# A change to a kernel

A Trainium2 kernel in raw Bass. Each change is traced through the code before it is run; then its result is given, and at the end why.

## The inputs

From the reference program:

~~~python
kernel_name = 'mk_cond_seq_d4_seqx_r8_0c1cfa'
~~~

The reference program's inputs, by name, type and shape:

~~~text
x: float32 [2, 512, 128]
cond_1024: float32 [2, 128]
fside_1x1xSxS_0: float32 [1, 1, 512, 512]
L0_cond_norm_g: float32 [128]
L0_cond_norm_b: float32 [128]
L0_cond_Wq: float32 [128, 128]
L0_cond_bq: float32 [128]
L0_cond_Wk: float32 [128, 128]
L0_cond_bk: float32 [128]
L0_cond_Wv: float32 [128, 128]
L0_cond_bv: float32 [128]
L0_cond_emb_W: float32 [128, 256]
L0_cond_emb_b: float32 [256]
L0_cond_sn_g: float32 [128]
L0_cond_sn_b: float32 [128]
L0_cond_out_W: float32 [128, 128]
L0_cond_out_b: float32 [128]
L1_cond_ada_w: float32 [128, 768]
L1_cond_ada_b: float32 [768]
L1_cond_ssm_w1: float32 [128, 128]
L1_cond_ssm_b1: float32 [128]
L1_cond_ssm_w2: float32 [128, 128]
L1_cond_ssm_b2: float32 [128]
L1_cond_ff_w1: float32 [128, 256]
L1_cond_ff_b1: float32 [256]
L1_cond_ff_w2: float32 [256, 128]
L1_cond_ff_b2: float32 [128]
L2_cond_norm1_g: float32 [128]
L2_cond_norm1_b: float32 [128]
L2_cond_Wq: float32 [128, 128]
L2_cond_Wk: float32 [128, 128]
L2_cond_Wv: float32 [128, 128]
L2_cond_Wo: float32 [128, 128]
L2_cond_norm2_g: float32 [128]
L2_cond_norm2_b: float32 [128]
L2_cond_W1: float32 [128, 512]
L2_cond_W2: float32 [512, 128]
L2_cond_ada_W: float32 [128, 768]
L2_cond_ada_b: float32 [768]
L3_cond_qkv_w: float32 [384, 128]
L3_cond_q_bias: float32 [128]
L3_cond_v_bias: float32 [128]
L3_cond_scale_mul: float32 [1, 16, 1, 1]
L3_cond_proj_w: float32 [128, 128]
L3_cond_proj_b: float32 [128]
L3_cond_fc1_w: float32 [512, 128]
L3_cond_fc1_b: float32 [512]
L3_cond_fc2_w: float32 [128, 512]
L3_cond_fc2_b: float32 [128]
L3_cond_ada_w: float32 [768, 128]
L3_cond_ada_b: float32 [768]
~~~

## The kernel

This version passes the check below. Parts that the changes do not touch are left out, as marked.

~~~python
from contextlib import ExitStack
import numpy as np
import concourse.bass as bass
from concourse import mybir
ALU = mybir.AluOpType
ACT = mybir.ActivationFunctionType
AX = mybir.AxisListType
F32 = mybir.dt.float32
F32R = mybir.dt.float32r
P = 128
B, T, H, DH = 2, 512, 16, 8
TT = T // P
HG = 4
NG = B * H // HG
NE = NG * HG * TT
GB = H // HG
SP = 32
ROLES = 4
SHIFT_ROLE = 3
RING = 3
LN_SCALE, ROOT_LN_SCALE = 2.0 ** 16, 2.0 ** 8
WARM = (8, 0, 4)
NPROB = 16
BOUND, BIAS_RANGE = 60.0, 80.0
BANKS = 3
LAG = 26
LN_EPS = [1e-5, 1e-5, 1e-6, 1e-6, 1e-5, 1e-5, 1e-6, 1e-6]
NLN = len(LN_EPS)
LN_STATE = [0, None, 1, 2, 3, 4, 5, 6]
SHIFTED = (0, 4, 6)
NMOD = 20
NUP = 7
NO_BIAS = (3, 4)
W_LOADS = [
    [("ones", 128), ("center", 128), ("cond", 2), ("scales", 16), ("vec", 100)],
    [("mod0", 256), ("ident", 128), ("blocks", 128), ("l0_q", 128),
     ("l0_k", 128), ("l0_v", 128), ("l0_bq", 128), ("l0_bv", 128), ("l0_o", 128)],
    [("mod", 18 * 128), ("l1_a", 128), ("l1_b", 128), ("l1_c", 256), ("l1_d", 256)],
    [("cos", 512), ("sin", 512), ("qcos", 512), ("qsin", 512), ("l2_q", 128), ("l2_qr", 128), ("l2_k", 128),
     ("l2_kr", 128), ("l2_v", 128), ("l2_o", 512), ("sumsel", HG), ("sumwide", 128), ("l2_a", 512), ("l2_b", 512)],
    [("l3_q", 128), ("l3_k", 128), ("l3_v", 128), ("l3_bv", 128), ("l3_o", 512), ("l3_a", 512), ("l3_b", 512)],
]
NHID = 11
VEC = {}
_at = 0
for _name, _n in [("modb", NMOD), ("g", 2 * NLN), ("b", 2 * NLN), ("outb", 2 * NUP), ("eps", NLN), ("bk", 1),
                  ("hidden", NHID), ("l3_bq", 1), ("scale", 1)]:
    VEC[_name] = _at
    _at += _n
NVEC = 100
MLPS = [
    (2, 1, "l1_a", "l1_b", 0, ACT.Gelu, 1),
    (3, 2, "l1_c", "l1_d", 1, ACT.Gelu_apprx_tanh, 2),
    (5, 4, "l2_a", "l2_b", 3, ACT.Gelu, 4),
    (7, 4, "l3_a", "l3_b", 7, ACT.Gelu_apprx_tanh, 6),
]
MLPS_BLOCKS = {m[2]: m[1] for m in MLPS}
def build(nc, xT, loads, bias_q, bias_k, rows_q, rows_k, out):
    ctx = ExitStack()
    with ctx:
        def sb(name, shape, dt=F32):
            return ctx.enter_context(nc.sbuf_tensor(name, shape, dt))
        def sem(name):
            return ctx.enter_context(nc.semaphore(name))
        wt, load_of = {}, {}
        tiles = []
        for n, cols in enumerate(W_LOADS):
            tile = sb(f"weights{n}", [P, sum(c for _, c in cols)])
            tiles.append(tile)
            at = 0
            for name, c in cols:
                wt[name] = tile[:, at:at + c]
                load_of[name] = n
                at += c
        vec = wt["vec"]
        ones, center_w, ident, blocks, sumsel = wt["ones"], wt["center"], wt["ident"], wt["blocks"], wt["sumsel"]
        state = [sb(f"state{k}", [P, B, T]) for k in range(2)]
        state_b = sb("state_b", [P, B, T])
        xc = sb("xc", [P, B, T])
        sq = sb("sq", [P, B, T])
        lnv = sb("lnv", [P, B, T])
        rstd = sb("rstd", [P, B, T])
        xn = sb("xn", [P, B, T])
        xm = sb("xm", [P, B, T])
        hid = sb("hid", [P, 4, B, T])
        silc = sb("silc", [P, 2])
        mods = sb("mods", [P, NMOD, B])
        scale1 = sb("scale1", [P, NLN - 1, B])
        ln_a = sb("ln_a", [P, NLN, B])
        ln_t = sb("ln_t", [P, NLN - 1, B])
        ln_b = sb("ln_b", [P, NLN, B])
        hid_b = sb("hid_b", [P, NHID, B])
        gate = sb("gate", [P, NUP, B])
        gate_b = sb("gate_b", [P, NUP, B])
        qs = sb("qs", [P, B, T])
        qd = hid[:, 0]
        qe = hid[:, 1]
        qp = hid[:, 2]
        qmx = sb("qmx", [P, B, TT * H])
        qsum = sb("qsum", [P, B, TT * H])
        kmx = sb("kmx", [P, B, 4])
        ke = hid[:, 3]
        ktok = lnv
        vtok = sq
        qT = rstd
        ysb = qs
        silh = xc
        qh = [hid[:, t].bitcast(F32R) for t in range(2)]
        ql = [hid[:, 2 + t].bitcast(F32R) for t in range(2)]
        vx = sb("vx", [P, NG, TT, HG, SP])
        qg = [sb(f"qg{u}", [P, T], F32R) for u in range(RING)]
        kg = [sb(f"kg{u}", [P, HG, T], F32R) for u in range(RING)]
        diag = sb("diag", [P, T])
        mx = [sb(f"mx{u}", [P, TT * HG]) for u in range(2)]
        nmx = [sb(f"nmx{u}", [P, TT, 2, HG], F32R) for u in range(2)]
        mrow = [sb(f"mrow{u}", [HG * 2, T], F32R) for u in range(2)]
        prob = [sb(f"prob{n}", [P, 2, T]) for n in range(NPROB // 2)]
        osb = [sb(f"osb{u}", [P, T]) for u in range(2)]
        inv = [sb(f"inv{u}", [P, TT * HG]) for u in range(2)]
        onorm = hid[:, :, :, :].rearrange("p a b t -> p (a b) t")
        junk = [sb(f"junk{n}", [P, T]) for n in range(2)]
        ctxm = junk[0][:, 0:B * P].rearrange("p (b n) -> p b n", b=B)
        bq_sb = wt["mod"][:, 0:TT * T].rearrange("p (q n) -> p q n", q=TT)
        bk_all = sb("bias_k", [P, TT, T])
        bk_sb = [bk_all[:, t, :] for t in range(TT)]
        qmul = sb("qmul", [P, 3])
        warm = sb("warm", [P, T], mybir.dt.bfloat16)
        flag = sb("flag", [1, 1], mybir.dt.int32)
        smax = sb("smax", [1, 3])
        bmax = sb("bmax", [P, TT])
        bmin = sb("bmin", [P, TT])
        brange = sb("brange", [P, TT])
        over = sb("over", [P, 1])
        over_all = sb("over_all", [P, 1])
        scratch = {(a, t): nc.dram_tensor(f"split_{t}{a}", [NG * HG * DH, ROLES, T], F32).ap()
                   for a in range(2) for t in "qk"}
        ps = ctx.enter_context(nc.psum_tensor("ps", [P, 8, T], F32))
        ld_x = [sem(f"ld_x{b}") for b in range(B)]
        ld_w = [sem(f"ld_w{n}") for n in range(len(W_LOADS))]
        ld_bq, ld_bk = sem("ld_bias_q"), sem("ld_bias_k")
        s_silc, s_modmm, s_mod, s_modok = sem("silu_cond"), sem("mod_products"), sem("mod_steps"), sem("mods_ready")
        s_x, s_xb = sem("x_ready"), sem("x_plus_bias")
        s_xc, s_sq, s_var, s_lnv, s_rstd, s_xnn, s_ln = (
            sem(n) for n in ("ln_centered", "ln_square", "ln_var", "ln_log", "ln_rstd", "ln_scaled", "ln_out"))
        s_hbmm, s_hb = sem("hidden_bias_products"), sem("hidden_bias")
        s_m1, s_hid, s_m2 = sem("mlp_first"), sem("mlp_hidden"), sem("mlp_second")
        s_q0, s_k0, s_v0 = sem("l0_q"), sem("l0_k"), sem("l0_v")
        s_qstep, s_qd, s_qe, s_qp = sem("l0_q_steps"), sem("l0_q_shifted"), sem("l0_q_exp"), sem("l0_q_probs")
        s_kstep, s_kb, s_ke = sem("l0_k_steps"), sem("l0_k_shift"), sem("l0_k_exp")
        s_vtok, s_ktT, s_ktok, s_ctx, s_ctxm, s_qTp, s_qT, s_y, s_ysb, s_silh, s_o0 = (
            sem(n) for n in ("l0_v_ready", "l0_k_turned", "l0_k_tokens", "l0_ctx", "l0_ctx_ready", "l0_q_turned",
                             "l0_q_features", "l0_y", "l0_y_ready", "l0_silu", "l0_out"))
        s_rows = sem("rows_written")
        s_warm = sem("warm_zeros")
        s_ones, s_qmul = sem("ones_rows"), sem("scale_clipped")
        att = []
        for a in range(3):
            att.append({n: sem(f"{n}{a}") for n in (
                "stage0", "stage1", "stage2", "b_raw", "b_exp", "pv", "o_copied", "o_spread",
                "o_norm") + (("bias_exp", "dv_biased", "gp_biased", "o_sum", "o_inv") if a == 2 else
                             ("mrow_in0", "mrow_in1", "a_score", "a_max", "nm_hi", "nm_lo", "m_turned", "m_row", "o_log", "o_rec"))})
            if a == 1:
                att[a]["b_score"] = sem("b_score1")
            if a < 2:
                att[a] |= {n: sem(f"{n}{a}") for n in (
                    "qkv", "rot", "qsum", "hi", "lo", "split_w0", "split_w1", "split_w2", "v_mm", "v_ready", "proj", "t1", "t2", "qf",
                    "nrm", "q_scale", "ln")}
        BOUNDED = 2
        s_flag0, s_over, s_flag, s_bmax, s_bshift, s_bdiag, s_bspread, s_bks = (
            sem(n) for n in ("flag_steps", "over_bounds_summed", "flag", "bias_max", "bias_shifted", "bias_diag",
                             "bias_shift_spread", "bias_k_shifted"))
        s_out = sem("out_written")
        def w(name, a=0, n=P):
            return wt[name][:, a:a + n]
        def prob_of(e):
            return prob[e % NPROB // 2][:, e % 2, :]
        def out_bank(v, i):
            return 6 + i % 2 if v == BOUNDED else 6
        def turn_bank(v, i):
            return 6 + i % 2 if v == BOUNDED else 7
        def v1(name, k=0):
            return vec[:, VEC[name] + k:VEC[name] + k + 1]
        def x_ready(eng, k, b):
            if k == 0:
                eng.wait_ge(ld_x[b], 16)
            else:
                eng.wait_ge(s_x, 2 * (k - 1) + b + 1)
        def loaded(eng, name):
            eng.wait_ge(ld_w[load_of[name]], 16)
        def nth(n, b):
            return 2 * n + b + 1
        def by_bound(eng, program):
            eng.wait_ge(s_flag, 1)
            unbounded = eng.value_load(flag[0:1, 0:1], min_val=0, max_val=1)
            with eng.If(unbounded == 0):
                program(BOUNDED)
            with eng.Else():
                program(1)
        mlp_base, at = [], 0
        for m in MLPS:
            mlp_base.append(at)
            at += 2 * m[1]
        up_of_mlp = {m[6]: n for n, m in enumerate(MLPS)}
        block = ctx.enter_context(nc.Block())
        @block.sync
        def _(sp):
            sp.dma_start(state[0][:, 0, :], xT[:, 0, :]).then_inc(ld_x[0], 16)
            sp.dma_start(tiles[0][:], loads[0]).then_inc(ld_w[0], 16)
            sp.dma_start(state[0][:, 1, :], xT[:, 1, :]).then_inc(ld_x[1], 16)
            for n in range(1, len(W_LOADS)):
                sp.dma_start(tiles[n][:], loads[n]).then_inc(ld_w[n], 16)
            sp.dma_start(bk_all[:], bias_k).then_inc(ld_bk, 16)
            sp.wait_ge(s_modmm, 1)
            sp.dma_start(bq_sb, bias_q).then_inc(ld_bq, 16)
            for a in range(2):
                for t, rows in (("q", rows_q), ("k", rows_k)):
                    sp.dma_start(scratch[a, t][:, SHIFT_ROLE, :], rows).then_inc(s_rows, 16)
            for a in range(2):
                s = att[a]
                def send(piece):
                    b, rows = ((0, slice(0, SP)), (0, slice(SP, P)), (1, slice(0, P)))[piece]
                    count = rows.stop - rows.start
                    done = att[a][f"split_w{piece}"]
                    for t in range(2):
                        dst = scratch[a, "qk"[t]][b * P + rows.start:b * P + rows.stop]
                        sp.wait_ge(att[a]["hi"], 2 * b + t + 1)
                        sp.dma_start((dst[:, 0:2, :], dst[:, 0:3:2, :])[t],
                                     qh[t][rows, b, :].bitcast(F32).unsqueeze(1).to_broadcast([count, 2, T])).then_inc(done, 16)
                        sp.wait_ge(att[a]["lo"], 2 * b + t + 1)
                        sp.dma_start(dst[:, 2 - t, :], ql[t][rows, b, :].bitcast(F32)).then_inc(done, 16)
                def groups(v):
                    s = att[v]
                    def stage(i):
                        if i >= RING:
                            sp.wait_ge(s["b_raw"], 16 * (i - RING + 1))
                        if i in (0, 1, GB):
                            sp.wait_ge(att[a][f"split_w{(0, 1, GB).index(i)}"], 16 * 4)
                        done = s[f"stage{i % RING}"]
                        sp.dma_start(qg[i % RING][:].bitcast(F32),
                                     scratch[a, "q"][i * SP:(i + 1) * SP].rearrange("d r n -> (d r) n")).then_inc(done, 16)
                        for j in range(HG):
                            rows = slice(SP * j, SP * (j + 1))
                            sp.dma_start(kg[i % RING][rows, j, :].bitcast(F32), scratch[a, "k"][(i * HG + j) * DH:(i * HG + j + 1) * DH].rearrange("d r n -> (d r) n")
                                         ).then_inc(done, 16)
                    def stage_m(i):
                        sp.wait_ge(s["m_row"], i + 1)
                        for t in range(2):
                            sp.dma_start(qg[i % RING][SHIFT_ROLE + ROLES * t::SP, :].bitcast(F32),
                                         mrow[i % 2][t * HG:(t + 1) * HG, :].bitcast(F32)).then_inc(s[f"mrow_in{i % 2}"], 16)
# ... lines 250 to 272 left out
        def _(pe):
            mm = nc.tensor.matmul
            def keep_warm(count, bank):
                for _ in range(count):
                    mm(ps[:, bank, :], warm[:, 0:P], warm[:], start=True, stop=True)
            def center(n, b):
                if LN_STATE[n] is None:
                    pe.wait_ge(s_ysb, b + 1)
                    src = ysb
                else:
                    x_ready(pe, LN_STATE[n], b)
                    src = state[LN_STATE[n] % 2]
                mm(ps[:, b, :], center_w, src[:, b, :], start=True, stop=True).then_inc(s_xc, 1)
            def variance(n, b):
                pe.wait_ge(s_sq, nth(n, b))
                mm(ps[:, 2 + b, :], ones, sq[:, b, :], start=True, stop=True).then_inc(s_var, 1)
            def norm(n):
                for b in range(B):
                    center(n, b)
                for b in range(B):
                    variance(n, b)
            def mlp_first(m, b, j):
                n, nb, w1 = MLPS[m][0:3]
                c = b * nb + j
                if j == 0:
                    pe.wait_ge(s_ln, nth(n, b))
                if c >= 4:
                    pe.wait_ge(s_hid, mlp_base[m] + c - 3)
                mm(ps[:, 4 + c % 4, :], w(w1, j * P), xm[:, b, :], start=True, stop=True).then_inc(s_m1, 1)
            def mlp_second(m):
                _, nb, _, w2, _, _, _ = MLPS[m]
                def term(b, j):
                    pe.wait_ge(s_hid, mlp_base[m] + b * nb + j + 1)
                    return mm(ps[:, b, :], w(w2, j * P), hid[:, j, b, :], start=(j == 0), stop=(j == nb - 1))
                return term
            def branch_and_norm(terms, term, done, n, following=None):
                for j in range(terms):
                    last = term(0, j)
                last.then_inc(done, 1)
                for j in range(terms):
                    if j == 1 and n is not None:
                        center(n, 0)
                    if j == 2 and n is not None:
                        variance(n, 0)
                    last = term(1, j)
                last.then_inc(done, 1)
                if n is None:
                    return
                if terms == 1:
                    center(n, 0)
                if terms == 2:
                    variance(n, 0)
                center(n, 1)
                if terms == 1:
                    variance(n, 0)
                if following is not None:
                    mlp_first(following, 0, 0)
                variance(n, 1)
            def mlp(m, n, begun=0, following=None):
                nb = MLPS[m][1]
                for c in range(begun, 2 * nb):
                    mlp_first(m, c // nb, c % nb)
                branch_and_norm(nb, mlp_second(m), s_m2, n, following)
            def attention(a):
                s = att[a]
                def softmax(v):
                    s = att[v]
                    ring = 2 * BANKS if v == BOUNDED else BANKS
                    def a_block(n):
                        i, qt, j = n // 16, n % 16 // 4, n % 4
                        if n % 16 == 0:
                            pe.wait_ge(s[f"stage{i % RING}"], (1 + HG) * 16 * (i // RING + 1))
                        if n >= BANKS:
                            pe.wait_ge(s["a_max"], n - BANKS + 1)
                        mm(ps[:, BANKS + n % BANKS, :], qg[i % RING][:, qt * P:(qt + 1) * P], kg[i % RING][:, j, :],
                           start=True, stop=True).then_inc(s["a_score"], 1)
                    def turn_max(i):
                        pe.wait_ge(s["nm_lo"], i + 1)
                        if i >= 1:
                            pe.wait_ge(s["m_row"], i)
                        if i >= 3:
                            pe.wait_ge(s["o_log"], i - 2)
                        for qt in range(TT):
                            last = nc.tensor.transpose(ps[0:2 * HG, 7, qt * P:(qt + 1) * P],
                                                       nmx[i % 2][:, qt, :, :].rearrange("p t j -> p (t j)").bitcast(F32),
                                                       ident)
                        last.then_inc(s["m_turned"], 1)
                    def score(e):
                        i, kt, j = e // 16, e % 16 // 4, e % 4
                        if e % 16 == 0:
                            if v == BOUNDED:
                                pe.wait_ge(s[f"stage{i % RING}"], (1 + HG) * 16 * (i // RING + 1))
                            else:
                                pe.wait_ge(s[f"mrow_in{i % 2}"], 32 * (i // 2 + 1))
                        if e >= ring:
                            pe.wait_ge(s["b_exp"], e - ring + 1)
                        mm(ps[:, e % ring, :], kg[i % RING][:, j, kt * P:(kt + 1) * P], qg[i % RING][:],
                           start=True, stop=True).then_inc(s["b_raw"], 1)
                    def values(n):
                        i, kt = n // TT, n % TT
                        if v == BOUNDED:
                            pe.wait_ge(s["dv_biased"], 3 * (n + 1))
                            pe.wait_ge(s["gp_biased"], n + 1)
                        else:
                            pe.wait_ge(s["b_exp"], 4 * n + 4)
                        if kt == 0:
                            pe.wait_ge(att[a]["v_ready"], TT * (1 + i // GB))
                            if v == BOUNDED and i >= 2:
                                pe.wait_ge(s["o_norm"], i - 1)
                            if v != BOUNDED and i >= 1:
                                pe.wait_ge(s["o_copied"], i)
                        for j in range(HG):
                            last = mm(ps[SP * j:SP * (j + 1), out_bank(v, i), :], vx[:, i, kt, j, :], prob_of(4 * n + j),
                                      start=(kt == 0), stop=(kt == TT - 1))
                        last.then_inc(s["pv"], 1)
                    def turn_sums(i):
                        pe.wait_ge(s["o_copied"], i + 1)
                        for qt in range(TT):
                            last = mm(ps[:, turn_bank(v, i), qt * HG:(qt + 1) * HG], osb[i % 2][:, qt * P:(qt + 1) * P], sumsel,
                                      start=True, stop=True)
                        last.then_inc(s["o_sum"], 1)
                    def spread_sums(i):
                        pe.wait_ge(s["o_copied"], i + 1)
                        if i >= 1:
                            pe.wait_ge(s["o_log"], i)
                        pe.wait_ge(s["m_row"], min(i + 3, NG))
                        mm(ps[:, 7, :], wt["sumwide"], osb[i % 2][:], start=True, stop=True).then_inc(s["o_spread"], 1)
                    def spread(i):
                        pe.wait_ge(s["o_inv"], i + 1)
                        for qt in range(TT):
                            for j in range(HG):
                                wide = inv[i % 2][:, qt * HG + j:qt * HG + j + 1].to_broadcast([P, SP])
                                last = mm(ps[SP * j:SP * (j + 1), turn_bank(v, i), qt * P:(qt + 1) * P], wide, ident, start=True, stop=True)
                        last.then_inc(s["o_spread"], 1)
                    pe.wait_ge(att[a]["rot"], (8, 2)[a])
                    pe.wait_ge(att[a]["qf"], 4)
                    pe.wait_ge(att[a]["v_ready"], B * TT)
                    if v != BOUNDED:
                        for n in range(LAG):
                            if n == 20:
                                turn_max(0)
                            a_block(n)
                    back = 13 if v == BOUNDED else ring + 3
                    for e in range(NE + back - 2):
                        i = e // 16
                        if e < NE:
                            score(e)
                        if v != BOUNDED and e + LAG < NE:
                            a_block(e + LAG)
                        if e >= back and (e - back) % 4 == 0:
                            values((e - back) // 4)
                        if v != BOUNDED and e % 16 == 9 and i + 1 < NG:
                            turn_max(i + 1)
                        if v == 0 and e == NE - 8:
                            pe.wait_ge(s_bdiag, TT)
                            mm(ps[:, BANKS, :], ones, diag[:], start=True, stop=True).then_inc(s_bspread, 1)
                            pe.wait_ge(s_flag0, 3)
                            mm(ps[:, BANKS + 1, 0:1], ones, over_all[:], start=True, stop=True).then_inc(s_over, 1)
                        if v != BOUNDED and e % 16 == 13 and 1 <= i < NG:
                            spread_sums(i - 1)
                        if v == BOUNDED and e % 16 == 3 and 2 <= i:
                            turn_sums(i - 2)
                        if v == BOUNDED and e % 16 == 7 and 2 <= i:
                            spread(i - 2)
                    keep_warm(WARM[2], 5)
                    if v == BOUNDED:
                        turn_sums(NG - 1)
                        spread(NG - 1)
                    else:
                        spread_sums(NG - 1)
                    def project(b, g):
                        pe.wait_ge(s["o_norm"], b * GB + g + 1)
                        return mm(ps[:, b, :], w(("l2_o", "l3_o")[a], g * P), onorm[:, b * GB + g, :],
                                  start=(g == 0), stop=(g == GB - 1))
                    branch_and_norm(GB, project, att[a]["proj"], (5, 7)[a], following=(2, 3)[a])
                if a == 0:
                    for b in range(B):
                        pe.wait_ge(s_ln, nth(4, b))
                        if b == 0:
                            loaded(pe, "l2_q")
                        for n, name in enumerate(("l2_q", "l2_qr", "l2_k", "l2_kr")):
                            if b:
                                pe.wait_ge(s["rot"], n + 1)
                            mm(ps[:, 4 + n, :], w(name), xm[:, b, :], start=True, stop=True).then_inc(s["qkv"], 1)
                        for t in range(TT):
                            last = mm(ps[:, b, t * P:(t + 1) * P], xm[:, b, t * P:(t + 1) * P], w("l2_v"),
                                      start=True, stop=True)
                        last.then_inc(s["v_mm"], 1)
                else:
                    for b in range(B):
                        pe.wait_ge(s_ln, nth(6, b))
                        for n, name in enumerate(("l3_q", "l3_k")):
                            mm(ps[:, 4 + 2 * b + n, :], w(name), xm[:, b, :], start=True, stop=True).then_inc(s["qkv"], 1)
                        for t in range(TT):
                            last = mm(ps[:, b, t * P:(t + 1) * P], xm[:, b, t * P:(t + 1) * P], w("l3_v"),
                                      start=True, stop=True)
                        last.then_inc(s["v_mm"], 1)
                        for n in range(2 * b, 2 * b + 2):
                            pe.wait_ge(s["t1"], n + 1)
                            if n >= 2:
                                pe.wait_ge(s["t2"], n - 1)
                            mm(ps[:, 2 + n % 2, :], blocks, (xc, sq)[n % 2][:, n // 2, :],
                               start=True, stop=True).then_inc(s["qsum"], 1)
                if a == 0:
                    softmax(0)
                else:
                    by_bound(pe, softmax)
            pe.wait_ge(s_warm, 1)
            keep_warm(WARM[0], 7)
            loaded(pe, "ones")
            pe.wait_ge(s_silc, 1)
            norm(0)
            loaded(pe, "l0_q")
            for b in range(B):
                pe.wait_ge(s_ln, nth(0, b))
                for t in range(TT):
                    last = mm(ps[:, 4 + b, t * P:(t + 1) * P], xm[:, b, t * P:(t + 1) * P], w("l0_q"), start=True, stop=True)
                last.then_inc(s_q0, 1)
                for t in range(TT):
                    last = mm(ps[:, b, t * P:(t + 1) * P], xm[:, b, t * P:(t + 1) * P], w("l0_v"), start=True, stop=True)
                last.then_inc(s_v0, 1)
                mm(ps[:, 2 + b, :], w("l0_k"), xm[:, b, :], start=True, stop=True).then_inc(s_k0, 1)
            for j in range(NMOD):
                if j == 2:
                    loaded(pe, "mod")
                wj = w("mod0", j * P) if j < 2 else w("mod", (j - 2) * P)
                last = mm(ps[:, 7, 2 * j:2 * j + 2], wj, silc[:], start=True, stop=True)
            last.then_inc(s_modmm, 1)
            pe.wait_ge(s_mod, 1)
            for b in range(B):
                pe.wait_ge(s_ke, b + 1)
                for t in range(TT):
                    last = nc.tensor.transpose(ps[:, 6 + b, t * P:(t + 1) * P], ke[:, b, t * P:(t + 1) * P], ident)
                last.then_inc(s_ktT, 1)
            for b in range(B):
                pe.wait_ge(s_ktok, b + 1)
                pe.wait_ge(s_vtok, b + 1)
                for t in range(TT):
                    last = mm(ps[:, b, 0:P], ktok[:, b, t * P:(t + 1) * P], vtok[:, b, t * P:(t + 1) * P],
                              start=(t == 0), stop=(t == TT - 1))
                last.then_inc(s_ctx, 1)
            for b in range(B):
                pe.wait_ge(s_qp, b + 1)
                for t in range(TT):
                    last = nc.tensor.transpose(ps[:, 4 + b, t * P:(t + 1) * P], qp[:, b, t * P:(t + 1) * P], ident)
                last.then_inc(s_qTp, 1)
            for b in range(B):
                pe.wait_ge(s_qT, b + 1)
                pe.wait_ge(s_ctxm, b + 1)
                mm(ps[:, 2 + b, :], ctxm[:, b, :], qT[:, b, :], start=True, stop=True).then_inc(s_y, 1)
            norm(1)
            pe.wait_ge(s_modok, 6)
            for n, _, w1, _, first, _, _ in MLPS:
                loaded(pe, w1)
                for j in range(MLPS_BLOCKS[w1]):
                    c = first + j
                    last = mm(ps[:, 7, 2 * c:2 * c + 2], w(w1, j * P), ln_b[:, n, :], start=True, stop=True)
            last.then_inc(s_hbmm, 1)
            def l0_out(b, _):
                pe.wait_ge(s_silh, b + 1)
                return mm(ps[:, b, :], w("l0_o"), silh[:, b, :], start=True, stop=True)
            keep_warm(WARM[1], 2)
            branch_and_norm(1, l0_out, s_o0, 2)
            mlp(0, 3)
            mlp(1, 4)
            attention(0)
            mlp(2, 6, begun=1)
            loaded(pe, "l3_q")
            attention(1)
            mlp(3, None, begun=1)
        @block.vector
        def _(dv):
            V = nc.vector
            V.memset(warm[:], 0.0).then_inc(s_warm, 1)
            def norm(n, b):
                dv.wait_ge(s_rstd, nth(n, b))
                dv.wait_ge(s_xc, nth(n, b))
                if n in SHIFTED:
                    V.scalar_tensor_tensor(out=xn[:, b, :], in0=ps[:, b, :], scalar=ln_a[:, n, b:b + 1],
                                           in1=rstd[:, b, :], op0=ALU.mult, op1=ALU.mult).then_inc(s_xnn, 1)
                    dv.wait_ge(s_xnn, nth(SHIFTED.index(n), b))
                    V.tensor_scalar(xm[:, b, :], xn[:, b, :], ln_b[:, n, b:b + 1], None, ALU.add).then_inc(s_ln, 1)
                else:
                    V.scalar_tensor_tensor(out=xm[:, b, :], in0=ps[:, b, :], scalar=ln_a[:, n, b:b + 1],
                                           in1=rstd[:, b, :], op0=ALU.mult, op1=ALU.mult).then_inc(s_ln, 1)
            def update(k, b, ready, base):
                dv.wait_ge(ready, base + b + 1)
                if k in NO_BIAS:
                    x_ready(dv, k, b)
                    src = state[k % 2]
                else:
                    dv.wait_ge(s_xb, [0, 1, 2, None, None, 3, 4][k] * 2 + b + 1)
                    src = state_b
                V.scalar_tensor_tensor(out=state[(k + 1) % 2][:, b, :], in0=ps[:, b, :], scalar=gate[:, k, b:b + 1],
                                       in1=src[:, b, :], op0=ALU.mult, op1=ALU.add).then_inc(s_x, 1)
            def update_and_norm(k, ready, base, n):
                for b in range(B):
                    update(k, b, ready, base)
                for b in range(B):
                    if n is not None:
                        norm(n, b)
            def split_pair(s, b, t, src, ready, count):
                dv.wait_ge(ready, count)
                dv.wait_ge(s["hi"], 2 * b + t + 1)
                V.tensor_tensor(ql[t][:, b, :], src, qh[t][:, b, :].bitcast(F32), ALU.subtract).then_inc(s["lo"], 1)
            def attention(a):
                s = att[a]
                if a == 0:
                    for b in range(B):
                        for t in range(2):
                            dst = xn[:, b, :] if t == 0 else junk[b][:]
                            for n in range(2 * t, 2 * t + 2):
                                name, turned = (("qcos", xc), ("qsin", sq), ("cos", lnv), ("sin", rstd))[n]
                                dv.wait_ge(s["qkv"], 4 * b + n + 1)
                                V.tensor_tensor(turned[:, b, :], ps[:, 4 + n, :], wt[name], ALU.mult).then_inc(s["rot"], 1)
                            dv.wait_ge(s["rot"], 4 * b + 2 * t + 2)
                            x1, x2 = ((xc, sq), (lnv, rstd))[t]
                            V.tensor_tensor(dst, x1[:, b, :], x2[:, b, :], ALU.add).then_inc(s["qf"], 1)
                        for t in range(2):
                            split_pair(s, b, t, xn[:, b, :] if t == 0 else junk[b][:], s["qf"], 2 * b + t + 1)
                else:
                    def values(b):
                        dv.wait_ge(s["v_mm"], b + 1)
                        if b == 0:
                            dv.wait_ge(att[0]["pv"], NE // HG)
                        for t in range(TT):
                            V.tensor_tensor(vx[:, b * GB:(b + 1) * GB, t, :, 0:DH],
                                            ps[:, b, t * P:(t + 1) * P].rearrange("p (g j d) -> p g j d", g=GB, j=HG),
                                            wt["l3_bv"].rearrange("p (g j d) -> p g j d", g=GB, j=HG),
                                            ALU.add).then_inc(s["v_ready"], 1)
                    for b in range(B):
                        for t in range(2):
                            dv.wait_ge(s["qsum"], 2 * b + t + 1)
                            V.tensor_scalar((lnv, rstd)[t][:, b, :], ps[:, 2 + t, :], 1e-24, None,
                                            ALU.max).then_inc(s["t2"], 1)
                        if b == 0:
                            dv.wait_ge(s["q_scale"], 1)
                            V.tensor_scalar(qmul[:, 2:3], qmul[:, 1:2], ROOT_LN_SCALE, None, ALU.mult).then_inc(s["q_scale"], 1)
                            dv.wait_ge(s["q_scale"], 2)
                        for t in range(2):
                            n = 2 * b + t
                            dv.wait_ge(s["nrm"], n + 1)
                            if t == 0:
                                dv.wait_ge(s["rot"], b + 1)
                            src = xn[:, b, :] if t == 0 else ps[:, 5 + 2 * b, :]
                            V.scalar_tensor_tensor(out=(xn, qs)[t][:, b, :], in0=src,
                                                   scalar=(qmul[:, 2:3], ROOT_LN_SCALE)[t], in1=(lnv, rstd)[t][:, b, :],
                                                   op0=ALU.mult, op1=ALU.mult).then_inc(s["qf"], 1)
                        for t in range(2):
                            split_pair(s, b, t, (xn, qs)[t][:, b, :], s["qf"], 2 * b + t + 1)
                        values(b)
                def softmax(v):
                    s = att[v]
                    def maximum(n):
                        i, c = n // 16, n % 16
                        dv.wait_ge(s["a_score"], n + 1)
                        dst = mx[i % 2][:, c:c + 1]
                        bank = ps[:, BANKS + n % BANKS, :]
                        if v == 0:
                            V.tensor_reduce(dst, bank, AX.X, ALU.max).then_inc(s["a_max"], 1)
                        else:
                            if n >= 2:
                                dv.wait_ge(s["a_max"], n - 1)
                            V.tensor_tensor_reduce(junk[n % 2][:], bank, bq_sb[:, c // 4, :], 1.0, -3e38,
                                                   ALU.add, ALU.max, dst).then_inc(s["a_max"], 1)
                        if c == 15:
                            dv.wait_ge(s["a_max"], n + 1)
                            if i >= 2:
                                dv.wait_ge(s["m_turned"], i - 1)
                            m = mx[i % 2][:].rearrange("p (q j) -> p q j", q=TT)
                            V.tensor_scalar(nmx[i % 2][:, :, 0, :], m, -1.0, None, ALU.mult).then_inc(s["nm_hi"], 1)
                            dv.wait_ge(s["nm_hi"], i + 1)
                            V.scalar_tensor_tensor(out=nmx[i % 2][:, :, 1, :], in0=m, scalar=-1.0,
                                                   in1=nmx[i % 2][:, :, 0, :].bitcast(F32), op0=ALU.mult,
                                                   op1=ALU.subtract).then_inc(s["nm_lo"], 1)
                    def invert(i):
                        dv.wait_ge(s["o_sum"], i + 1)
                        if i >= 2:
                            dv.wait_ge(s["o_spread"], i - 1)
                        V.reciprocal(inv[i % 2][:], ps[:, turn_bank(v, i), 0:TT * HG]).then_inc(s["o_inv"], 1)
                    def normalise(i):
                        if v == BOUNDED:
                            dv.wait_ge(s["o_spread"], i + 1)
                            by = ps[:, turn_bank(v, i), :]
                        else:
                            dv.wait_ge(s["o_rec"], i + 1)
                            by = rstd[:, i % 2, :]
                        V.tensor_tensor(onorm[:, i, :], osb[i % 2][:], by, ALU.mult).then_inc(s["o_norm"], 1)
                    def add_bias(e):
                        bank = ps[:, e % BANKS, :]
                        dv.wait_ge(s["b_raw"], e + 1)
                        V.tensor_tensor(bank, bank, bk_sb[e % 16 // 4], ALU.add).then_inc(s["b_score"], 1)
                    if v != BOUNDED:
                        for n in range(NE):
                            maximum(n)
                            if v == 1 and n >= LAG:
                                add_bias(n - LAG)
                            if n % 16 == 8 and n // 16 >= 3:
                                normalise(n // 16 - 3)
                        for e in range(NE - LAG, NE):
                            if v == 1:
                                add_bias(e)
                            if e == NE - 12:
                                if v == 0:
                                    bias_maxima()
                                    bias_range()
                                normalise(NG - 3)
                        if v == 0:
                            bias_shift()
                        normalise(NG - 2)
                        normalise(NG - 1)
                    else:
                        for n in range(NE // HG):
                            i, kt = n // TT, n % TT
                            if n == 0:
                                dv.wait_ge(s["bias_exp"], TT)
                            dv.wait_ge(s["b_exp"], 4 * n + 2)
                            pair = prob[4 * n % NPROB // 2]
                            V.tensor_tensor(pair[:], pair[:], bk_sb[kt].unsqueeze(1).to_broadcast([P, 2, T]),
                                            ALU.mult).then_inc(s["dv_biased"], 2)
                            dv.wait_ge(s["b_exp"], 4 * n + 4)
                            V.tensor_tensor(prob_of(4 * n + 2), prob_of(4 * n + 2), bk_sb[kt],
                                            ALU.mult).then_inc(s["dv_biased"], 1)
                            if kt == 3 and i >= 1:
                                invert(i - 1)
                            if kt == 0 and i >= 2:
                                normalise(i - 2)
                        normalise(NG - 2)
                        invert(NG - 1)
                        normalise(NG - 1)
                if a == 0:
                    softmax(0)
                else:
                    by_bound(dv, softmax)
            def bias_maxima():
                dv.wait_ge(ld_bq, 16)
                V.tensor_reduce(bmax[:], bq_sb, AX.X, ALU.max).then_inc(s_bmax, 1)
                dv.wait_ge(s_bmax, 1)
                for t in range(TT):
                    V.tensor_scalar(diag[:, t * P:(t + 1) * P], ident, bmax[:, t:t + 1], float(P),
                                    ALU.mult, ALU.mult).then_inc(s_bdiag, 1)
            def bias_range():
                V.tensor_reduce(bmin[:], bq_sb, AX.X, ALU.min).then_inc(s_bmax, 1)
                dv.wait_ge(s_bmax, 2)
                V.tensor_tensor(brange[:], bmax[:], bmin[:], ALU.subtract).then_inc(s_bmax, 1)
                dv.wait_ge(s_bmax, 3)
                V.tensor_reduce(over[:], brange[:], AX.X, ALU.max).then_inc(s_bmax, 1)
                dv.wait_ge(s_bmax, 4)
                V.tensor_scalar(over_all[:], over[:], BIAS_RANGE, None, ALU.is_gt).then_inc(s_flag0, 1)
            def bias_shift():
                for t in range(TT):
                    V.tensor_scalar(bq_sb[:, t, :], bq_sb[:, t, :], bmax[:, t:t + 1], None,
                                    ALU.subtract).then_inc(s_bshift, 1)
                dv.wait_ge(s_bspread, 1)
                dv.wait_ge(ld_bk, 16)
                for t in range(TT):
                    V.tensor_tensor(bk_sb[t], bk_sb[t], ps[:, BANKS, :], ALU.subtract).then_inc(s_bks, 1)
                dv.wait_ge(s_over, 1)
                V.tensor_tensor(smax[:, 2:3], ps[0:1, BANKS + 1, 0:1], smax[:, 1:2], ALU.add).then_inc(s_flag0, 1)
                dv.wait_ge(s_flag0, 4)
                V.tensor_scalar(flag[:], smax[:, 2:3], 0.0, None, ALU.is_gt).then_inc(s_flag, 1)
            dv.wait_ge(ld_w[0], 16)
# ... lines 735 to 822 left out
        def _(act):
            A = nc.scalar.activation
            def log_exp_table():
                nc.scalar.preload_act_table_set("natural_log_exp_and_others")
            def norm(n, terms=1):
                log_exp_table()
                def square(b):
                    act.wait_ge(s_xc, nth(n, b))
                    A(sq[:, b, :], ps[:, b, :], ACT.Square).then_inc(s_sq, 1)
# ... lines 832 to 841 left out
            def mlp(m):
                _, nb, _, _, bias, func, _ = MLPS[m]
                base = mlp_base[m]
                if m == 0:
                    act.wait_ge(s_hb, 1)
                for b in range(B):
                    for j in range(nb):
                        act.wait_ge(s_m1, base + b * nb + j + 1)
                        A(hid[:, j, b, :], ps[:, 4 + (b * nb + j) % 4, :], func,
                          bias=hid_b[:, bias + j, b:b + 1]).then_inc(s_hid, 1)
# ... lines 852 to 886 left out
                    def m_row(i):
                        act.wait_ge(s["m_turned"], i + 1)
                        if i >= 2:
                            act.wait_ge(s[f"mrow_in{i % 2}"], 32 * (i // 2))
                        A(mrow[i % 2][:], ps[0:2 * HG, 7, :], ACT.Copy).then_inc(s["m_row"], 1)
                    def copy_o(i):
                        act.wait_ge(s["pv"], TT * (i + 1))
                        if i >= 2:
                            act.wait_ge(s["o_norm"], i - 1)
                        A(osb[i % 2][:], ps[:, out_bank(v, i), :], ACT.Copy).then_inc(s["o_copied"], 1)
                    def invert(i):
                        act.wait_ge(s["o_spread"], i + 1)
                        A(lnv[:, i % 2, :], ps[:, 7, :], ACT.Ln).then_inc(s["o_log"], 1)
                        act.wait_ge(s["o_log"], i + 1)
                        if i >= 2:
                            act.wait_ge(s["o_norm"], i - 1)
                        A(rstd[:, i % 2, :], lnv[:, i % 2, :], ACT.Exp, scale=-1.0).then_inc(s["o_rec"], 1)
# ... lines 904 to 975 left out
        def _(gp):
            G = nc.gpsimd
# ... lines 978 to 983 left out
            def biased(k):
                for b in range(B):
                    x_ready(gp, k, b)
                    G.tensor_scalar(state_b[:, b, :], state[k % 2][:, b, :], gate_b[:, k, b:b + 1], None,
                                    ALU.add).then_inc(s_xb, 1)
            def attention(a):
                s = att[a]
                def softmax(v):
                    s = att[v]
                    if v == BOUNDED:
                        gp.wait_ge(s["bias_exp"], TT)
                        for n in range(NE // HG):
                            i, kt = n // TT, n % TT
                            gp.wait_ge(s["b_exp"], 4 * n + 4)
                            G.tensor_tensor(prob_of(4 * n + 3), prob_of(4 * n + 3), bk_sb[kt],
                                            ALU.mult).then_inc(s["gp_biased"], 1)
# ... lines 1000 to 1009 left out
def kernel(**inputs):
# ... lines 1011 to 1014 left out
    def strips(w):
        o = np.zeros((GB, HG, SP, P), f)
        o[:, :, :DH] = w.reshape(GB, HG, DH, P)
        return o.reshape(GB, P, P).transpose(1, 0, 2).reshape(P, GB * P)
    def blocked(w):
        return w.reshape(-1, P, w.shape[1]).transpose(1, 0, 2).reshape(P, -1)
# ... lines 1021 to 1025 left out
    cos, sin = np.tile(cos, (H, 1)), np.tile(sin, (H, 1))
# ... lines 1027 to 1039 left out
    def twice(cols):
        return np.stack([c for c in cols for _ in range(B)], 1)
    vec = np.zeros((P, NVEC), f)
    def put(name, cols):
        cols = cols.reshape(P, -1)
        vec[:, VEC[name]:VEC[name] + cols.shape[1]] = cols
# ... lines 1046 to 1050 left out
    put("eps", np.tile(np.array(LN_EPS, f), (P, 1)))
# ... lines 1052 to 1056 left out
    def wide(row):
        return np.tile(row[None], (P, 1))
# ... lines 1059 to 1082 left out
    arrays["rows_k"] = np.tile((np.arange(DH) < 2).astype(f)[None, :, None], (NG * HG, 1, T)).reshape(-1, T)
    nc = bacc.Bacc("TRN2", target_bir_lowering=False, num_devices=1)
    ap = {n: nc.dram_tensor(n, a.shape, F32, kind="ExternalInput").ap() for n, a in arrays.items()}
    out = nc.dram_tensor("outT", [P, B, T], F32, kind="ExternalOutput").ap()
# ... lines 1087 to 1091 left out
~~~

## The check

Each version is built for the chip and then run in the instruction-level simulator with its race detector on. The run must end, and the outputs must be finite and agree with the reference within bounds. A version can fail by a data race, a semaphore race, a deadlock, NaN or inf, wrong values, a read of memory that it has not written, or a refusal by the build. The simulator fills memory that was never written with NaN and refuses most reads of bytes that still belong to an earlier tile.

## Change 1, to the kernel above

~~~diff
--- before.py
+++ after.py
@@ -19,7 +19,7 @@
 SHIFT_ROLE = 3
 RING = 3
 LN_SCALE, ROOT_LN_SCALE = 2.0 ** 16, 2.0 ** 8
-WARM = (8, 0, 4)
+WARM = (8, 4, 0)
 NPROB = 16
 BOUND, BIAS_RANGE = 60.0, 80.0
 BANKS = 3
~~~

### Trace

1. The diff has one hunk with one line: `WARM = (8, 0, 4)` becomes `(8, 4, 0)`.
   - `keep_warm(WARM[0], 7)` is unaltered.
   - `keep_warm(WARM[1], 2)`, placed before `branch_and_norm(1, l0_out, s_o0, 2)`, goes from 0 to 4 matmuls into PSUM bank 2.
   - `keep_warm(WARM[2], 5)` in `softmax` goes from 4 to 0 matmuls into bank 5.
   - No semaphore, shape or buffer is added.

2. Operands of the added matmuls: `mm(ps[:, bank, :], warm[:, 0:P], warm[:], start=True, stop=True)`. `warm` is bf16 [128, 512]. DVE fills it with `V.memset(warm[:], 0.0).then_inc(s_warm, 1)`, and PE did `pe.wait_ge(s_warm, 1)` before the first warm run. The output is 512 fp32 columns, one bank, so it is legal. Each such matmul writes zeros over all 128 partitions of bank 2.

3. Removed matmuls: could anything depend on the four writes to bank 5? `keep_warm` has no wait and no `then_inc`, so no count moves. In `softmax`, bank 5 is a score bank in the `a_block` or bounded score ring, whose readers consume earlier contents. Next on PE come `spread_sums(NG - 1)`, or `turn_sums` and `spread`, each with its own wait: `o_copied`, `o_log`, `m_row`, `o_inv`. None of these waits stood inside the removed calls. Removing writes takes away only accesses, so this half closes for both `attention(0)` and `attention(1)`.

4. Who uses bank 2 just before the added call? PE order there is:
   - `mm(ps[:, 2 + b, :], ctxm[:, b, :], qT[:, b, :], ...)` puts y for b=0 in bank 2 and for b=1 in bank 3.
   - `norm(1)` runs `center(1, 0)`, `center(1, 1)`, `variance(1, 0)`, `variance(1, 1)`.
   - The hidden-bias products go to bank 7, then `keep_warm(4, 2)`.

   The y contents are safe: `center(1, b)` waits `s_ysb >= b+1`, which the name "l0_y_ready" ties to the copy out of bank 2 + b.

5. `variance(1, 0)` is `mm(ps[:, 2 + b, :], ones, sq[:, b, :], ...).then_inc(s_var, 1)` with b=0, so bank 2 now holds the variance of norm 1, batch 0. It runs after `s_sq >= nth(1,0) = 3`. `s_var` becomes 3 there, and 4 after `variance(1, 1)` in bank 3. The consumer must read `ps[:, 2, :]` to form `lnv` and then `rstd` (the semaphores `ln_log` and `ln_rstd`). The ScalarE tail of `norm` is left out (lines 832 to 841), but the printed chain `s_var`, `s_lnv`, `s_rstd` has no other source for the value.

6. Does PE wait for that read before the warm writes? The waits between `variance(1, 1)` and `keep_warm(WARM[1], 2)` are `pe.wait_ge(s_modok, 6)` and `loaded(pe, w1)` for the four MLP weights. `loaded` orders only DMAs. `s_modok` is "mods_ready", about `ln_b` and its companions made from the condition products. Its increments are left out, but DVE `norm(1, b)` itself uses `ln_a[:, n, b:b + 1]`, data of that same modulation setup, and so points to the setup preceding norm 1 rather than following its logarithm. Nothing printed makes it a signal for the variance read.

7. Could a later wait cover it? In `l0_out` stands `pe.wait_ge(s_silh, b + 1)`. SiLU output follows `s_ln` of norm 1, which follows `s_rstd`, hence the variance read. In the old version this guarded every later write to bank 2, including `variance(2, 0)`. The added call is issued ahead of that wait, so it does not help.

8. Running it: PE finishes `variance(1, 1)` and issues 1+2+4+4 = 11 two-column products into bank 7, then four zero matmuls into bank 2. ScalarE, released by `s_var` 3, reads bank 2 at some unrelated moment. PE program order puts the zeros after the variance write but says nothing about the other engine's read. The Trainium skill's PSUM page states that a TensorE write and a ScalarE or VectorE access on the same bank and quadrant at once is a collision that hardware does not arbitrate. If the zeros land first, the logarithm sees only eps, giving wrong values.

9. Bank 2 after the call: `variance(2, 0)` comes later in PE order and starts a fresh group, so nothing else is damaged.

10. Weighing: the removal closes. The added bank 2 writes against the norm 1 variance read have no ordering wait, and the race detector should meet this before any value comparison. The remaining doubt is an unseen increment of `s_modok`. The forecast is a data race on PSUM bank 2.

Verdict before the run: it fails with a data race (chance of passing: 9 in 100).

### Result

The version failed with a data race.

~~~text
PsumBankConflict: PSUM bank conflict (core 0): PE WRITE(ps) and the earlier Activation READ(ps) both use PSUM bank 2, partitions 0-31, and nothing orders them: the earlier instruction is Activation instruction #18 and engine PE is only synchronized with Activation instructions through #17.
Prior Instruction I-4459 : ACT Activation wait:S[ln_var]>=3 out=[dt.float32@lnv_set:[[1024, 128], [1, 512]]] in=[dt.float32@ps_set+1024:[[4096, 128], [1, 512]], dt.float32@weights0_set+341:[[374, 128], [1, 1]], 1, 0] func=ActivationFunctionType.Ln  update:S[ln_log]++1
Current Instruction I-470 :  PE Matmult out=[dt.float32@ps_set+1024:[[4096, 128], [1, 512]]] in=[dt.bfloat16@warm_set:[[512, 128], [1, 512]], dt.bfloat16@warm_set:[[512, 128], [1, 128]]] start_tensor_calc=True stop_tensor_calc=True tile_size=(128, 128) tile_position=(0, 0) 
~~~

## Trying a fix

Step 5 names this reader and step 6 the missing wait: Activation instruction #18, the `ACT.Ln` on `ln_var` >= 3, reads bank 2 while PE is synchronized through #17 only. The warm call needs a bank whose readers PE has awaited; bank 5 qualifies through `s_qT` >= 2.

~~~diff
--- before.py
+++ after.py
@@ -532,5 +532,5 @@
                 pe.wait_ge(s_silh, b + 1)
                 return mm(ps[:, b, :], w("l0_o"), silh[:, b, :], start=True, stop=True)
-            keep_warm(WARM[1], 2)
+            keep_warm(WARM[1], 5)
             branch_and_norm(1, l0_out, s_o0, 2)
             mlp(0, 3)
~~~

Bank 5 last holds the transposes of `qp` for b=1. Its copy to `qT` is awaited by `pe.wait_ge(s_qT, b + 1)` before the second y product, well ahead of the warm call. The next writer is `mlp_first`, also on PE, with `start=True`. No count or space changes. The remaining risk is a reader of bank 5 in the left-out lines, or a fault hidden behind the first one; both look unlikely. Chance of passing: 95 in 100.

The patched version passed the check.

The run confirms that bank 5 clears the conflict and that the whole change passes; the patched version was not run on a chip. The patch cures the fault and gives up nothing: the same four matmuls stay in place, with no added wait. That the copy to `qT` is what reads bank 5 rests on left-out lines. The removal at the end of `softmax` was not tested alone.

## Why change 1 failed

The rule is in the message and in the Trainium skill's page on PSUM: two engines on one bank and quadrant need an ordering. Before the change the middle count was zero, and PE's next write to bank 2, `variance(2, 0)`, came after the `s_silh` wait in `l0_out`.

A chip could be harmed (not run): the page says a collision is not arbitrated and corrupts reads. Zeros that land before the Ln would also leave it eps alone.

The trace in hindsight. The forecast was right. Steps 5 to 8 decided it, and they hold: the 11 hidden-bias products and the `s_var` count recount correctly.

Step 5 inferred the reader from the semaphore chain because the tail of the ScalarE `norm` is left out; the message confirms it. Step 6 left open the unseen increments of `s_modok`; the message settles that for this read. Step 4 rested on the name of `s_ysb` for the copy out of bank 2, and the message does not test that. Step 7's link from `s_ln` to `s_silh` lies in left-out lines. The removal in step 3 drew no report before the stop, and none in the patched version, which ran to the end.

To carry over. When dummy matmuls are switched on between two phases, find each other engine's last read or write of their PSUM bank before that point, and a PE wait, placed ahead of the dummies, that follows that access. A wait inside the next phase comes too late.
